# A change to a kernel

A Trainium2 kernel in raw Bass. Each change is traced through the code before it is run; then its result is given, and at the end why.

## The kernel

This version passes the check below. Parts that the changes do not touch are left out, as marked.

~~~python
from contextlib import ExitStack
import numpy as np
import concourse.bass as bass
from concourse import mybir
ALU=mybir.AluOpType; ACT=mybir.ActivationFunctionType; AX=mybir.AxisListType
F32=mybir.dt.float32; I32=mybir.dt.int32; U32=mybir.dt.uint32; BF16=mybir.dt.bfloat16
P=128; D=64; M=16384; NT=M//P; EPS=1e-5
HALVES=[(0,slice(0,D)),(1,slice(D,P))]
GI=16
AI=32
T=256; C=64; NC=T//C; LANES=2; ITERS=64//2//LANES
DECAY=-0.6065306597126334
PE_STEPS="xg proj glin vtok zz ss BKt At gtk bon G1 G2 L p2 x2 p4 x4 p8 x8 EE MKV E2 Z0 Z1 W W1T Sp0 O0 U1 Sp1 O1 U2 Sp2 O2 U3 O3 h0 yT wo".split()
ACT_STEPS="xs V th za sgt tw ta sq e1 e2 e3 lnk rn BKs Ats gts bons p2s p4s p8s EEs MKVs E2s Z0s W1Ts S1 S2 S3 Os osq lnv rstd h0s yTs".split()
DVE_STEPS="oneh sg w cs cm a kq ssm kn A R b0 B t1 kp K rk g1 g2 l o d1 d2 d4 d8 Z1 W U1 U2 U3 mu oc var on gw gb bv ob og h".split()
COLS="b_w b_a k_k k_a r_k mr mw mk mv ma mg b_w2 b_a2 nk_a".split()
A_STEPS=dict(pe="xT qkv sc PT pv oT pj".split(), act="xs xTs q ex PTs oTs".split(), dve="kb vb mx sb sm rc on h".split())
G_STEPS=dict(pe="xT hg".split(), act="xs xTs hgs".split(), dve="ms rs md rd".split())
Y_STEPS=dict(pe=["h0","h1","y0","h2","y1","h3","y2","y3"], act=[f"g{e}" for e in range(4)], dve=["b0","b1"])
NE=262144; EC=NE//P
RC=EC
CW=64; NCH=RC//CW; NB=3; FPC=2
OOB=float(1<<20)
BIG=1e30
ROW=24
KBIAS=0x20000000
LOC=11; XL=7
class Lane:
    def __init__(self,banks,pe,act,dve,first):
        self.ps=banks; self.pe=pe; self.act=act; self.dve=dve; self.first=first
def merge_at(j,half):
    start=sum(14+i for i in range(1,j))
    return (start+1+(half*(1+j)))%2
def network():
    steps=[("x",1<<b,1<<lv if lv<LOC else 0) for lv in range(1,LOC+1) for b in range(lv-1,-1,-1)]
    for j in range(1,XL+1):
        steps+=[("sign",j,0),("move",2*j-1,0)]+[("x",16<<b,0) for b in range(j-1,-1,-1)]
        steps+=[("move",2*j,0)]+[("x",1<<b,0) for b in range(LOC-1,-1,-1)]
    return steps
def prog(nc, x, embT_d, w1T_d, tb1_d, w2T_d, rows_d, proj_d, wv_d, ag_d, lora_d, bg_d, wo_d, cols_d,
         gam_d, wr_d, br_d, w1_d, b1_d, w2_d, b2_d, qkv_d, proj1_d, wg_d, att_d, lw1_d, lb1_d, lw2_d, lb2_d, fin_d, edges, out):
    with ExitStack() as ctx:
        sb=lambda n,s,d=F32: ctx.enter_context(nc.sbuf_tensor(n,s,d))
        pt=lambda n,s,d=F32: ctx.enter_context(nc.psum_tensor(n,s,d))
        sem=lambda n: ctx.enter_context(nc.semaphore(n))
        dram=lambda n,s,d=F32: nc.dram_tensor(n,s,d,kind="Internal").ap()
# ... lines 47 to 49 left out
        H=sb("h_res",[P,NT,D]); ident=sb("ident",[P,P]); ones_f=sb("ones_f",[P,P])
        A0=0; C0=12164; D0=31620; TOTAL=42300; S0=TOTAL-2*RC
        arena=sb("arena",[P,TOTAL])
        def bump(off,end):
            at=[off]
            def take(shape,dt=F32):
                n=int(np.prod(shape)); n=n if dt!=BF16 else (n+1)//2
                v=arena[:,at[0]:at[0]+n]; at[0]+=n
                assert at[0]<=end,(at[0],end)
                if dt!=F32: v=v.bitcast(dt)
                if len(shape)==2: v=v.rearrange("p (a b) -> p a b",b=shape[1])
                if len(shape)==3: v=v.rearrange("p (a b c) -> p a b c",b=shape[1],c=shape[2])
                return v
            take.at=at
            return take
        PS=[pt(f"bank{k}",[P,512]) for k in range(8)]
# ... lines 66 to 89 left out
        graw=front([P]); gx=front([P])
        lora=front([2,P]); bg=front([D]); wo=front([2,D])
        cols=front([len(COLS)]); rows=front([5,D])
        onesblk=front([P])
# ... lines 94 to 101 left out
        L=[]
        for l in range(LANES):
            B=Lane(PS[4*l:4*l+4],sem(f"pe_step_{l}"),sem(f"act_step_{l}"),sem(f"dve_step_{l}"),1); L.append(B)
            B.ld=sem(f"tokens_loaded_{l}"); B.tk=front([512],I32)
            B.oneh=front([4,T+1]).rearrange("p (v h) t -> p v h t",v=2); B.x=front([2,T]); B.h0=front([4,D]); B.th=front([T]); B.za=front([T])
            B.sg=front([2,T]); B.w=front([T]); B.a=front([T]); B.cs=front([T]); B.e1=front([T])
            B.e2=front([T]); B.e3=front([T]); B.kq=front([T]); B.kp=front([T])
            B.rk=front([T]); B.b0=front([T]); B.AR=front([4,2,D]); B.B=front([T]); B.K=front([T]); B.V=front([4,D])
            B.gt=front([4,D]); B.bon=front([4]); B.BK=front([2,4,D]); B.YA=front([4,2,D]); B.g1=front([4,2,D])
            B.g2=front([4,2,D]); B.lo=front([2,4,D]); B.pp=front([2,4,D]); B.p4=front([2,4,D]); B.p8=front([4,D])
            B.dta=front([4,D]); B.dtb=front([4,D]); B.EE=front([2,4,D]); B.E2=front([4,D]); B.Z0=front([4,2,D])
            B.Z1=front([4,2,D]); B.Wy=front([4,2,D]); B.W1T=front([4,D]); B.U=front([4,D]); B.S=front([4,D])
            B.O=front([4,D]); B.oc=front([4,D]); B.osq=front([4,D]); B.st=front([4,4]); B.yT=front([T])
            B.sq=B.osq.rearrange("p c d -> p (c d)"); B.rn=B.yT; B.cm=B.O.rearrange("p c d -> p (c d)")
        s_w=sem("weights_loaded"); s_c=sem("masks_ready"); s_cb=sem("masks_copied"); s_prep=sem("weights_ready");
        s_t=sem("table_matmul"); s_ta=sem("table_act"); s_tt=sem("table_ready"); s_out=sem("out_stored"); s_z=sem("zeros_ready"); s_g=sem("pool_chain")
        col=lambda n: cols[:,COLS.index(n):COLS.index(n)+1]
        STEPS=dict(pe=PE_STEPS,act=ACT_STEPS,dve=DVE_STEPS)
        def mk(eng,me):
            def wait(l,i,*names):
                for e,st,sm in (("pe",PE_STEPS,L[l].pe),("act",ACT_STEPS,L[l].act),("dve",DVE_STEPS,L[l].dve)):
                    at=[st.index(nm.split(":")[1]) for nm in names if nm.split(":")[0]==e]
                    if at: eng.wait_ge(sm,i*len(st)+max(at)+(2 if e=="dve" else 1))
                if me=="pe": nc.tensor.ldweights(zero_b[:,:],tile_position=(0,0))
            return wait
        def c4(t): return t.rearrange("p (c t) -> p c t",c=4)
        halves=HALVES
        s_mc=sem("layer_masks_ready")
        con=bump(D0+4400,S0)
# ... lines 131 to 136 left out
        xn=bump(C0,D0)([NT,D])
        sq=bump(C0+8192,D0)([NT,D])
        lst=sb("ln_stat",[P,4,NT])
        s_la=sem("norm_to_act"); s_lb=sem("norm_from_act"); s_lc=sem("norm_log")
        def lanes(pref,n,banks,first=0):
            return [Lane(PS[l*banks:(l+1)*banks],sem(f"{pref}_pe_{l}"),sem(f"{pref}_act_{l}"),sem(f"{pref}_dve_{l}"),first) for l in range(n)]
        big=bump(A0,C0); xTa=big([NT//2,P])
        take=bump(C0+8192,D0)
        GC=NT//2; lgs=take([GC,8]); t8=take([GC,8]); q0=take([GC,8]); q1=take([GC,8]); lg2=take([GC,8])
        m1=take([GC]); m2=take([GC]); i1=take([GC]); dd0=take([GC]); w12=take([2,GC]); iom=take([8])
        wfa=take([NT+4,8]); gT=take([8,512])
        FL=[]
        for l in range(2):
            B=Lane(PS[4*l:4*l+4],None,None,None,0); FL.append(B)
# ... lines 151 to 157 left out
        AL=lanes("attn1",4,2,first=1); take=bump(C0+8192,D0)
        for B in AL:
            B.xs=take([D]); B.xT=take([P]); B.Q=take([P]); B.K=take([8,D]); B.V=take([2,D]); B.E=take([8,D])
            B.PT=take([4,P]); B.mx=take([8]); B.rs=take([8]); B.o=take([D]); B.oT=take([P])
        GL=lanes("gat",2,4,first=1); take=bump(C0+8192,D0)
        for B in GL:
            B.xs=take([4,D]); B.xT=take([512]); B.tm=take([4,16])
        YL=lanes("ffn1",2,4,first=1); take=bump(D0,D0+5130)
        for B in YL:
# ... lines 167 to 170 left out
        def need(eng,B,steps,i,*names,gate=False):
            for e,sm in (("pe",B.pe),("act",B.act),("dve",B.dve)):
                at=[steps[e].index(nm.split(":")[1]) for nm in names if nm.split(":")[0]==e]
                if at: eng.wait_ge(sm,i*len(steps[e])+max(at)+1+(B.first if e=="dve" else 0))
        def ended(eng,L,steps,iters):
            for B in L:
                for e,sm in (("pe",B.pe),("act",B.act),("dve",B.dve)):
                    eng.wait_ge(sm,iters*len(steps[e])+(B.first if e=="dve" else 0))
        def four(t): return t.rearrange("p (a b) -> p a b",a=4)
        fin=sb("final_rows",[P,3,16])
        GT=32; NG=NT//GT
        fa_=bump(C0,C0+8192)
        FS=[]
        for k in range(2):
            F=Lane(None,None,None,None,0); FS.append(F)
# ... lines 186 to 196 left out
        x4=xTd.rearrange("(n p) t -> p n t",p=D); y4=yd.rearrange("(n p) (q f) -> p n q f",p=P,q=2)
        @block.sync
        def _(sp):
# ... lines 200 to 224 left out
            for l in range(LANES):
                sp.wait_ge(L[l].ld,16*(ITERS+1))
                sp.wait_ge(L[l].dve,ITERS*len(DVE_STEPS)+1); sp.wait_ge(L[l].pe,ITERS*len(PE_STEPS)); sp.wait_ge(L[l].act,ITERS*len(ACT_STEPS))
            for dst,src in [(fgam,gam_d),(fwr,wr_d),(fbr,br_d),(fw1,w1_d),(fb1,b1_d),(fw2,w2_d)]:
                sp.dma_start(dst,src).then_inc(s_fw,16)
# ... lines 230 to 254 left out
            with sp.Fori(0,GI) as i:
                for l in range(2):
                    need(sp,GL[l],G_STEPS,i,"act:xTs")
                    sp.dma_start(x4[:,bass.ds(i*2+l,1),:],GL[l].xT[0:D].unsqueeze(1)).then_inc(s_xst[l],16)
                    need(sp,GL[l],G_STEPS,i,"dve:rd")
                    sp.dma_start(t4[:,bass.ds((i*2+l)*4,4),:],nodeG[:,bass.ds((i*2+l)*4,4),:]).then_inc(s_tst[l],16)
            ended(sp,GL,G_STEPS,GI)
            for l in range(2): sp.wait_ge(s_xst[l],16*GI); sp.wait_ge(s_tst[l],16*GI)
            def y_load(i):
                for l in range(2):
                    if i: need(sp,YL[l],Y_STEPS,i-1,"pe:h3")
                    sp.dma_start(YL[l].xT[0:D].unsqueeze(1),x4[:,i*2+l:i*2+l+1,:]).then_inc(s_xld[l],16)
            def y_store(i):
                for q in range(2):
                    for l in range(2):
                        need(sp,YL[l],Y_STEPS,i,f"dve:b{q}")
                        sp.dma_start(y4[:,(i*2+l)*4:(i*2+l)*4+4,q,:],four(YL[l].ys[:,q,:])).then_inc(s_yst[q][l],16)
# ... lines 272 to 283 left out
            def y_in(i,first):
                for b in range(2):
                    if not first: sp.wait_ge(s_yu,2*i+b-1)
                    sp.dma_start(yb[b],yv[:,bass.ds((i*2+b)*8,8),:]).then_inc(s_yl[b],16)
# ... lines 288 to 294 left out
        def _(pool):
            G=nc.gpsimd; n=[0]
            def lk(ins):
                n[0]+=1; ins.then_inc(s_g,1); pool.wait_ge(s_g,n[0])
# ... lines 299 to 307 left out
            pool.wait_ge(s_mc,1)
            lk(G.memset(wo[:,:,:],0.0)); G.memset(lora[:,:,:],0.0).then_inc(s_z,1)
            pool.wait_ge(s_z,1)
            lk(G.iota(ip_i[:,:],pattern=[[P,2]],base=0,channel_multiplier=1))
# ... lines 312 to 323 left out
            for l in range(LANES): pool.wait_ge(L[l].ld,16*(ITERS+1))
            for l in range(LANES): pool.wait_ge(L[l].dve,ITERS*len(DVE_STEPS)+1); pool.wait_ge(L[l].pe,ITERS*len(PE_STEPS)); pool.wait_ge(L[l].act,ITERS*len(ACT_STEPS))
            G.memset(zfill,0.0).then_inc(s_zf,1)
            pool.wait_ge(s_i2,1)
# ... lines 328 to 355 left out
        def _(pe):
# ... lines 357 to 367 left out
            def it(i):
                def step(fn):
                    for l in range(LANES):
                        B=L[l]
                        r=fn(l,B,lambda *n: wait(l,i,*n))
                        r.then_inc(B.pe,1)
                def xg(l,B,w):
                    w("dve:oneh")
                    for v in range(2):
                        for a,(_,s) in enumerate(halves): r=mm(B.ps[0][s,:].rearrange("p (h t) -> p h t",h=2),tab[:,v,0:D],B.oneh[:,v,:,1-a:T+1-a],v==0,v==1)
                    return r
                step(xg)
                def proj(l,B,w):
                    w("act:xs")
                    for q in range(4):
                        for h,s in halves: r=mm(B.ps[q//2][s,(q%2)*T:(q%2+1)*T],wx[:,q,:],B.x[:,h,:])
                    return r
                step(proj)
                def glin(l,B,w):
                    r=mm(B.ps[2][:,:],gx,B.x.rearrange("p h t -> p (h t)"))
                    return r
                step(glin)
                def vtok(l,B,w):
                    for c in range(4):
                        for h,s in halves: r=mm(B.ps[3][s,c*D:(c+1)*D],B.x[:,h,c*D:(c+1)*D],vx)
                    return r
                step(vtok)
                def zz(l,B,w):
                    w("act:th","act:za")
                    mm(B.ps[1][:,0:T],lora[:,0,:],B.th[:,:]); return mm(B.ps[1][:,T:2*T],lora[:,1,:],B.za[:,:])
                step(zz)
                def ss(l,B,w):
                    w("act:sq","act:sgt")
                    return mm(B.ps[2][:,0:T],onesblk[:,:],B.sq[:,:])
                step(ss)
                def each(o,a,b,l,B):
                    for c in range(4):
                        for h,s in halves:
                            r=mm(o(c)[s],a(c)[s],b(c)[s])
                    return r
                def BKt(l,B,w):
                    w("act:tw","act:ta","dve:B","dve:K")
                    each(lambda c:B.ps[1][:,c*D:(c+1)*D],lambda c:B.B[:,c*D:(c+1)*D],lambda c:idh,l,B)
                    return each(lambda c:B.ps[1][:,T+c*D:T+(c+1)*D],lambda c:B.K[:,c*D:(c+1)*D],lambda c:idh,l,B)
                step(BKt)
                def At(l,B,w):
                    w("act:V","dve:A")
                    return each(lambda c:B.ps[3][:,c*D:(c+1)*D],lambda c:B.AR[:,c,0,:],lambda c:idh,l,B)
                step(At)
                def gtk(l,B,w):
                    w("dve:sg","dve:ssm")
                    for c in range(4):
                        for h,s in halves:
                            r=mm(B.ps[2][s,T+c*D:T+(c+1)*D],B.sg[:,h,c*D:(c+1)*D],bg[:,:])
                    return r
                step(gtk)
                def bon(l,B,w):
                    w("dve:rk","act:Ats")
                    for c in range(4):
                        for h,s in halves:
                            r=mm(B.ps[3][s,T+c:T+c+1],B.rk[s,c*D:(c+1)*D],col("r_k")[s])
                    return r
                step(bon)
                def G1(l,B,w):
                    w("dve:kq","dve:R","dve:rk")
                    return each(lambda c:B.ps[0][:,c*P:(c+1)*P],lambda c:B.B[:,c*D:(c+1)*D],lambda c:B.AR[:,c,:,:].rearrange("p a b -> p (a b)"),l,B)
                step(G1)
                def G2(l,B,w):
                    w("dve:ssm","act:gts")
                    return each(lambda c:B.ps[2][:,c*P:(c+1)*P],lambda c:B.K[:,c*D:(c+1)*D],lambda c:B.AR[:,c,:,:].rearrange("p a b -> p (a b)"),l,B)
                step(G2)
                def Lm(l,B,w):
                    w("act:BKs")
                    return each(lambda c:B.ps[1][:,c*D:(c+1)*D],lambda c:B.AR[:,c,0,:],lambda c:B.B[:,c*D:(c+1)*D],l,B)
                step(Lm)
                def p2(l,B,w):
                    w("dve:g1","dve:l","act:Ats","act:bons")
                    each(lambda c:B.ps[3][:,c*D:(c+1)*D],lambda c:B.g1[:,c,0,:],lambda c:B.lo[:,0,c,:],l,B)
                    return each(lambda c:B.ps[3][:,T+c*D:T+(c+1)*D],lambda c:B.lo[:,0,c,:],lambda c:B.g1[:,c,0,:],l,B)
                step(p2)
                def x2(l,B,w):
                    w("act:p2s","dve:d1")
                    return each(lambda c:B.ps[0][:,c*D:(c+1)*D],lambda c:B.pp[:,0,c,:],lambda c:B.dta[:,c,:],l,B)
                step(x2)
                def p4(l,B,w):
                    w("dve:g2")
                    each(lambda c:B.ps[2][:,c*D:(c+1)*D],lambda c:B.pp[:,1,c,:],lambda c:B.pp[:,0,c,:],l,B)
                    return each(lambda c:B.ps[2][:,T+c*D:T+(c+1)*D],lambda c:B.pp[:,0,c,:],lambda c:B.pp[:,1,c,:],l,B)
                step(p4)
                def x4(l,B,w):
                    w("act:p4s","dve:d2")
                    return each(lambda c:B.ps[0][:,T+c*D:T+(c+1)*D],lambda c:B.p4[:,0,c,:],lambda c:B.dtb[:,c,:],l,B)
                step(x4)
                def p8(l,B,w):
                    w("dve:o")
                    return each(lambda c:B.ps[1][:,c*D:(c+1)*D],lambda c:B.p4[:,1,c,:],lambda c:B.p4[:,0,c,:],l,B)
                step(p8)
                def x8(l,B,w):
                    w("act:p8s","dve:d4")
                    return each(lambda c:B.ps[1][:,T+c*D:T+(c+1)*D],lambda c:B.p8[:,c,:],lambda c:B.dta[:,c,:],l,B)
                step(x8)
                def EE(l,B,w):
                    w("dve:d8","act:p2s")
                    each(lambda c:B.ps[3][:,c*D:(c+1)*D],lambda c:B.dtb[:,c,:],lambda c:B.lo[:,1,c,:],l,B)
                    return each(lambda c:B.ps[3][:,T+c*D:T+(c+1)*D],lambda c:B.lo[:,1,c,:],lambda c:B.dtb[:,c,:],l,B)
                step(EE)
                def MKV(l,B,w):
                    return each(lambda c:B.ps[0][:,c*D:(c+1)*D],lambda c:B.g2[:,c,0,:],lambda c:B.V[:,c,:],l,B)
                step(MKV)
                def E2(l,B,w):
                    w("act:EEs","act:MKVs")
                    return each(lambda c:B.ps[0][:,T+c*D:T+(c+1)*D],lambda c:B.EE[:,0,c,:],lambda c:B.EE[:,1,c,:],l,B)
                step(E2)
                f2=lambda t: (lambda c: t[:,c,:,:].rearrange("p a b -> p (a b)"))
                def Z0(l,B,w):
                    w("act:MKVs")
                    return each(lambda c:B.ps[2][:,c*P:(c+1)*P],lambda c:B.dtb[:,c,:],f2(B.YA),l,B)
                step(Z0)
                def Z1(l,B,w):
                    w("act:Z0s","act:E2s")
                    return each(lambda c:B.ps[1][:,c*P:(c+1)*P],lambda c:B.E2[:,c,:],f2(B.Z0),l,B)
                step(Z1)
                def Wf(l,B,w):
                    w("dve:Z1")
                    return each(lambda c:B.ps[3][:,c*P:(c+1)*P],lambda c:B.EE[:,1,c,:],f2(B.Z1),l,B)
                step(Wf)
                def W1T(l,B,w):
                    w("dve:W")
                    return each(lambda c:B.ps[0][:,c*D:(c+1)*D],lambda c:B.Wy[:,c,1,:],lambda c:idh,l,B)
                step(W1T)
                uu=lambda B,c: (B.Wy[:,0,0,:] if c==0 else B.U[:,c,:])
                for c in range(4):
                    if c:
                        def U(l,B,w):
                            w("act:W1Ts",f"act:S{c}")
                            for h,s in halves: r=mm(B.ps[2][s,c*D:(c+1)*D],B.W1T[s,c,:],B.S[s,c,:])
                            return r
                        step(U)
                    if c<3:
                        def Sp(l,B,w):
                            if c: w(f"dve:U{c}")
                            for h,s in halves:
                                o=B.ps[1][s,c*D:(c+1)*D]
                                mm(o,B.BK[s,0,c,:],uu(B,c)[s],True,False)
                                r=mm(o,B.BK[s,1,c,:],B.V[s,c,:],False,c==0)
                                if c: r=mm(o,idh[s],B.S[s,c,:],False,True)
                            return r
                        step(Sp)
                    def Oc(l,B,w):
                        if c==3: w("dve:U3")
                        for h,s in halves:
                            o=B.ps[3][s,c*D:(c+1)*D]
                            mm(o,B.g1[s,c,1,:],uu(B,c)[s],True,False)
                            r=mm(o,B.g2[s,c,1,:],B.V[s,c,:],False,c==0)
                            if c: r=mm(o,B.AR[s,c,1,:],B.S[s,c,:],False,True)
                        return r
                    step(Oc)
                def h0(l,B,w):
                    for t in range(4):
                        for v in range(2):
                            r=mm(B.ps[1][:,T+t*D:T+(t+1)*D],B.oneh[:,v,t//2,1+(t%2)*P:1+(t%2)*P+P],tab[:,v,D:2*D],v==0,v==1)
                    return r
                step(h0)
                def yT(l,B,w):
                    w("dve:og")
                    return each(lambda c:B.ps[2][:,T+c*D:T+(c+1)*D],lambda c:B.oc[:,c,:],lambda c:idh,l,B)
                step(yT)
                def wof(l,B,w):
                    w("act:yTs")
                    for t in range(2):
                        r=mm(B.ps[0][:,T+t*P:T+(t+1)*P],B.yT[:,t*P:(t+1)*P],wo[:,:,:].rearrange("p h d -> p (h d)"))
                    return r
                step(wof)
            idh=i64
            with pe.Fori(0,ITERS) as i:
                it(i)
            for l in range(LANES): pe.wait_ge(L[l].dve,ITERS*len(DVE_STEPS)+1)
            pe.wait_ge(s_mc,1); pe.wait_ge(s_fw,16*10)
            def turned(g):
                pe.wait_ge(s_xn,g//8+1)
                if g>=2: pe.wait_ge(s_xs,g-1)
                for u in range(4): r=nc.tensor.transpose(PS[g%2][:,u*P:(u+1)*P],xn[:,8*g+2*u:8*g+2*u+2,:].rearrange("p a d -> p (a d)"),ident[:,:])
                r.then_inc(s_xt,1)
            def logits(g):
                pe.wait_ge(s_xs,g+1)
                for u in range(4):
                    for l,s in HALVES: r=mm(PS[(2,6)[g//8]+l][:,(4*(g%8)+u)*8:(4*(g%8)+u+1)*8],xTa[s,4*g+u,:],fwr[s,:])
                r.then_inc(s_lg,1)
# ... lines 556 to 568 left out
            LAST=8*NK
            def hidden(l,n):
                B=FL[l]; s=HALVES[l][1]
                if n>=2: pe.wait_ge(B.ge,n-1)
                mm(B.ps[n%2][:,:],fw1[s,n%8,:],xTa[s,4*(n//8):4*(n//8)+4,:].rearrange("p u t -> p (u t)")).then_inc(B.h,1)
            def expert(l,n):
                B=FL[l]; e=n%8; k=n//8; q=e//2; m=5*k+(0,1,3,4)[q]
                if e%2==0:
                    if q<2 and k: pe.wait_ge(B.mu,4*k-1+q)
                    if q==2: pe.wait_ge(B.mu,4*k+2)
                    if q==3: pe.wait_ge(B.ha,k) if k else pe.wait_ge(B.mu,1)
                pe.wait_ge(B.ge,n+1)
                mm(B.ps[2+m%2][HALVES[(e%2)^l][1],:],fw2[:,e,:],B.hT[:,n%2,:]).then_inc(B.y,1)
            def back(l,k):
                B=FL[l]; m=5*(k+1)+2
                pe.wait_ge(B.ad,3*k+3); pe.wait_ge(B.mu,4*k+5 if k+1<NK else 4*NK)
                for u in range(4): r=mm(B.ps[2+m%2][:,u*D:(u+1)*D],B.acc[:,k%2,u*P:(u+1)*P],i2)
                r.then_inc(B.bk,1)
# ... lines 587 to 597 left out
            with pe.Fori(0,AI) as i:
                def step(fn,*names):
                    for B in AL:
                        need(pe,B,A_STEPS,i,*names)
                        fn(B).then_inc(B.pe,1)
                def xT(B):
                    pe.wait_ge(B.dve,i*len(A_STEPS["dve"])+1)
                    return mm(B.ps[0][0:D,0:P],B.xs,ident[:,:])
                step(xT,"act:xs")
                def qkv(B):
                    for h,s in HALVES:
                        w=slice(h*D,(h+1)*D)
                        mm(B.ps[0][s,P:P+D],aw[0:D+1,0:D],B.xT[0:D+1,w])
                        mm(B.ps[0][s,P+D:2*P],aw[0:D+1,D:2*D],B.xT[0:D+1,w])
                        for _,s2 in HALVES: r=mm(B.ps[0][s2,2*P+h*D:2*P+(h+1)*D],B.xT[0:D+1,w],aw[0:D+1,2*D:3*D])
                    return r
                step(qkv,"act:xTs")
                step(lambda B: mm(B.ps[1][:,:],B.Q,B.K.rearrange("p h j -> p (h j)")),"act:q","dve:kb")
                def PT(B):
                    for g in range(4): r=mm(B.ps[1][:,g*P:(g+1)*P],B.E[:,2*g:2*g+2,:].rearrange("p a b -> p (a b)"),ident[:,:])
                    return r
                step(PT,"act:ex","dve:sb")
                def pv(B):
                    for h,s in HALVES:
                        for g in range(4):
                            r=mm(B.ps[0][s,384+g*16:384+(g+1)*16],B.PT[:,g,h*D:(h+1)*D],B.V[:,h,g*16:(g+1)*16])
                    return r
# ... lines 625 to 628 left out
            with pe.Fori(0,GI) as i:
                def step(fn,*names):
                    for B in GL:
                        need(pe,B,G_STEPS,i,*names)
                        fn(B).then_inc(B.pe,1)
                def xT(B):
                    for t in range(4): r=mm(B.ps[0][0:D,t*P:(t+1)*P],B.xs[:,t,:],ident[:,:])
                    return r
                step(xT,"act:xs")
                def hg(B):
                    for t in range(4): r=mm(B.ps[1][:,t*16:(t+1)*16],B.xT[0:D,t*P:(t+1)*P],gw[0:D])
                    return r
# ... lines 641 to 643 left out
                def h(e,B): return mm(B.ps[e%2][:,:],lw1[0:D,e,:],B.xT[0:D])
                def y(e,B):
                    for t in range(4): r=mm(four(B.ps[2+e//2][:,:])[:,t,(e%2)*D:(e%2+1)*D],B.hT[:,e%2,t*P:(t+1)*P],lw2[:,e,:])
                    return r
# ... lines 648 to 663 left out
        def _(act):
            A=nc.scalar
# ... lines 666 to 676 left out
            def it(i):
                def step(fn,*need):
                    for l in range(LANES):
                        wait(l,i,*need)
                        fn(L[l]).then_inc(L[l].act,1)
                for l in range(LANES):
                    wait(l,i,"dve:oneh")
                    act.dma_start(L[l].tk[:,:],xr[bass.ds((i+1)*LANES+l,1),:].broadcast_to((P,512))).then_inc(L[l].ld,16)
                step(lambda B:A.copy(B.x.rearrange("p h t -> p (h t)"),B.ps[0][:,:]),"pe:xg")
                step(lambda B:A.copy(B.V[:,:,:],c4(B.ps[3][:,0:T])),"pe:vtok")
                step(lambda B:A.activation(B.th[:,:],B.ps[1][:,0:T],ACT.Tanh),"pe:proj")
                step(lambda B:A.copy(B.za[:,:],B.ps[1][:,T:2*T]),"pe:proj")
                step(lambda B:A.activation(B.sg[:,:,:],B.ps[2][:,:].rearrange("p (h t) -> p h t",h=2),ACT.Tanh,scale=0.5),"pe:glin")
                step(lambda B:A.activation(B.w[:,:],B.ps[1][:,0:T],ACT.Tanh,scale=0.5,bias=col("b_w2")),"pe:zz")
                step(lambda B:A.activation(B.a[:,:],B.ps[1][:,T:2*T],ACT.Tanh,scale=0.5,bias=col("b_a2")),"pe:zz")
                step(lambda B:A.activation(B.sq[:,:],B.ps[0][:,T:2*T],ACT.Square,scale=col("k_k")),"pe:proj")
                step(lambda B:A.activation(B.e1[:,:],B.cs[:,:],ACT.Exp),"dve:cs")
                step(lambda B:A.activation(B.e2[:,:],B.cm[:,:],ACT.Exp),"dve:cm")
                step(lambda B:A.activation(B.e3[:,:],B.cs[:,:],ACT.Exp,scale=-1.0),"dve:cs")
                step(lambda B:A.activation(B.rn[:,:],B.b0[:,:],ACT.Ln,scale=float(2**30)),"dve:ssm")
                step(lambda B:A.activation(B.rn[:,:],B.rn[:,:],ACT.Exp,scale=-0.5,bias=lnb[:,0:1]),"act:lnk")
                step(lambda B:A.copy(B.BK[:,:,:,:],B.ps[1][:,:].rearrange("p (k c t) -> p k c t",k=2,c=4)),"pe:BKt")
                step(lambda B:A.copy(B.YA[:,:,1,:],c4(B.ps[3][:,0:T])),"pe:At")
                step(lambda B:A.copy(B.gt[:,:,:],c4(B.ps[2][:,T:2*T])),"pe:gtk")
                step(lambda B:A.copy(B.bon[:,:],B.ps[3][:,T:T+4]),"pe:bon")
                step(lambda B:A.copy(B.pp[:,:,:,:],B.ps[3][:,:].rearrange("p (k c t) -> p k c t",k=2,c=4)),"pe:p2")
                step(lambda B:A.copy(B.p4[:,:,:,:],B.ps[2][:,:].rearrange("p (k c t) -> p k c t",k=2,c=4)),"pe:p4")
                step(lambda B:A.copy(B.p8[:,:,:],c4(B.ps[1][:,0:T])),"pe:p8")
                step(lambda B:A.copy(B.EE[:,:,:,:],B.ps[3][:,:].rearrange("p (k c t) -> p k c t",k=2,c=4)),"pe:EE")
                step(lambda B:A.copy(B.YA[:,:,0,:],c4(B.ps[0][:,0:T])),"pe:MKV")
                step(lambda B:A.copy(B.E2[:,:,:],c4(B.ps[0][:,T:2*T])),"pe:E2")
                step(lambda B:A.copy(B.Z0[:,:,:,:],B.ps[2][:,:].rearrange("p (c a t) -> p c a t",a=2,c=4)),"pe:Z0")
                step(lambda B:A.copy(B.W1T[:,:,:],c4(B.ps[0][:,0:T])),"pe:W1T")
                for c in range(3):
                    step(lambda B:A.activation(B.S[:,c+1,:],B.ps[1][:,c*D:(c+1)*D],ACT.Copy,scale=B.e1[:,(c+1)*D-1:(c+1)*D]),f"pe:Sp{c}")
                step(lambda B:A.copy(B.O[:,:,:],c4(B.ps[3][:,0:T])),"pe:O3")
                step(lambda B:A.activation(B.osq[:,:,:],B.oc[:,:,:],ACT.Square),"dve:oc")
                step(lambda B:A.activation(B.st[:,:,2],B.st[:,:,1],ACT.Ln,scale=1.0/D,bias=lnb[:,1:2]),"dve:var")
                step(lambda B:A.activation(B.st[:,:,3],B.st[:,:,2],ACT.Exp,scale=-0.5),"act:lnv")
                step(lambda B:A.copy(B.h0[:,:,:],c4(B.ps[1][:,T:2*T])),"pe:h0")
                step(lambda B:A.copy(B.yT[:,:],B.ps[2][:,T:2*T]),"pe:yT")
            with act.Fori(0,ITERS) as i:
                it(i)
            for l in range(LANES): act.wait_ge(L[l].dve,ITERS*len(DVE_STEPS)+1)
            for l in range(LANES): act.wait_ge(L[l].ld,16*(ITERS+1))
            nl=[0]
            def norm_act(k):
                for c in range(2):
                    h=slice(c*D,(c+1)*D)
                    nl[0]+=1; act.wait_ge(s_la,nl[0])
                    A.activation(sq[:,h,:],xn[:,h,:],ACT.Square).then_inc(s_lb,1)
                    nl[0]+=1; act.wait_ge(s_la,nl[0])
                    A.activation(lst[:,2,h],lst[:,1,h],ACT.Ln,scale=1.0/D,bias=eps[:,0:1]).then_inc(s_lc,1)
                    act.wait_ge(s_lc,nl[0]//2)
                    A.activation(lst[:,3,h],lst[:,2,h],ACT.Exp,scale=-0.5).then_inc(s_lb,1)
            norm_act(0); norm_act(1)
            act.wait_ge(s_fw,16*10)
            for g in range(NK):
                act.wait_ge(s_xt,g+1)
                A.activation(xTa[:,4*g:4*g+4,:].rearrange("p u t -> p (u t)"),PS[g%2][:,:],ACT.Identity,scale=fgam[:,0:1],bias=fgam[:,1:2]).then_inc(s_xs,1)
            for c in range(2):
                act.wait_ge(s_gd,c+1)
                A.activation(dd0,dd0,ACT.Tanh,scale=0.5).then_inc(s_gt,1)
                for b in range(4*c,4*c+4):
                    act.wait_ge(s_wt,b+1)
                    A.copy(gT[:,b,:],PS[(4,5,0,1)[b%4]][:,:]).then_inc(s_ws,1)
            for n in range(8*NK):
                for B in FL:
# ... lines 745 to 750 left out
            with act.Fori(0,AI) as i:
                def step(fn,*names):
                    for l,B in enumerate(AL):
                        need(act,B,A_STEPS,i,*names)
                        fn(B,l).then_inc(B.act,1)
                def xs(B,l):
                    return A.copy(B.xs.unsqueeze(1),xn[:,bass.ds(i*4+l,1),:])
                step(xs)
                step(lambda B,l:A.copy(B.xT[0:D],B.ps[0][0:D,0:P]),"pe:xT")
                def q(B,l):
                    A.copy(B.Q[0:D,0:D],B.ps[0][0:D,P:P+D]); return A.copy(B.Q[D:P,D:P],B.ps[0][D:P,P:P+D])
                step(q,"pe:qkv")
                step(lambda B,l:A.activation(B.E,B.E,ACT.Exp,scale=8**-0.5),"dve:sb")
                step(lambda B,l:A.copy(B.PT.rearrange("p a b -> p (a b)"),B.ps[1][:,:]),"pe:PT")
                step(lambda B,l:A.copy(B.oT[0:D],B.ps[0][0:D,0:P]),"pe:oT")
            ended(act,AL,A_STEPS,AI)
            norm_act(3)
            def gat(i,first):
                def step(fn,*names):
                    for l,B in enumerate(GL):
                        need(act,B,G_STEPS,i,*names)
                        fn(B,l).then_inc(B.act,1)
                step(lambda B,l:A.copy(B.xs,xn[:,bass.ds((i*2+l)*4,4),:]))
                def xTs(B,l):
                    if not first: act.wait_ge(s_xst[l],16*i)
                    return A.copy(B.xT[0:D],B.ps[0][0:D,:])
                step(xTs,"pe:xT")
                def hgs(B,l):
                    return A.copy(nodeG[:,bass.ds((i*2+l)*4,4),0:16],B.ps[1][:,0:D].rearrange("p (t f) -> p t f",t=4))
                step(hgs,"pe:hg")
            gat(0,True)
# ... lines 782 to 796 left out
            for g in range(NG):
                F=FS[g%2]
# ... lines 799 to 807 left out
        def _(dve):
            V=nc.vector; n=[0]
            def lk(ins):
                n[0]+=1; ins.then_inc(s_v,1); dve.wait_ge(s_v,n[0])
# ... lines 812 to 841 left out
            for q,m in enumerate(["mr","mk","mw","ma"]):
                V.tensor_scalar(wx[:,q,:],raw[:,q,:],col(m),None,ALU.mult)
            V.tensor_scalar(vx,vraw[:,:],col("mv"),None,ALU.mult)
            V.tensor_scalar(cols[:,11:13],cols[:,0:2],0.5,None,ALU.mult)
            V.tensor_scalar(col("nk_a"),col("k_a"),-1.0,1.0,ALU.mult,ALU.add)
            lk(V.tensor_scalar(gx,graw,col("mg"),None,ALU.mult))
            V.tensor_tensor(wx[0:D],raw[0:D],wx[0:D],ALU.subtract)
            V.tensor_tensor(vx[0:D],vraw[0:D],vx[0:D],ALU.subtract)
            lk(V.tensor_tensor(gx[0:D],graw[0:D],gx[0:D],ALU.subtract))
            dve.wait_ge(s_t,2)
            bc=lambda r: rows[:,r,:].unsqueeze(1).broadcast_to((P,2,D))
            h0=tab[:,:,D:2*D]; xl=tab[:,:,0:D]
            lk(V.tensor_tensor(h0,L[0].ps[1][:,0:2*D].rearrange("p (v d) -> p v d",v=2),bc(0),ALU.add))
            def norm(dst,k):
                lk(V.tensor_reduce(tst[:,2:4],h0,AX.X,ALU.add))
                lk(V.tensor_scalar(tst[:,2:4],tst[:,2:4],1.0/D,None,ALU.mult))
                lk(V.tensor_tensor(dst,h0,tst[:,2:4].unsqueeze(2).broadcast_to((P,2,D)),ALU.subtract))
                lk(V.tensor_tensor(tm[:,:,:],dst,dst,ALU.mult))
                lk(V.tensor_reduce(tst[:,2:4],tm[:,:,:],AX.X,ALU.add))
                V.tensor_scalar(tst[:,2:4],tst[:,2:4],1.0/D,EPS,ALU.mult,ALU.add).then_inc(s_tv,1)
                dve.wait_ge(s_ta,3+2*k)
                lk(V.tensor_tensor(dst,dst,tst[:,0:2].unsqueeze(2).broadcast_to((P,2,D)),ALU.mult))
            norm(h0,0)
            lk(V.tensor_tensor(h0,h0,bc(1),ALU.mult))
            lk(V.tensor_tensor(h0,h0,bc(2),ALU.add))
            norm(xl,1)
            V.tensor_copy(tst[:,0:1],ip[:,0:1]).then_inc(L[0].dve,1)
# ... lines 869 to 873 left out
            NET=network(); at=[0]; hold=[0.0]; src=[0]; PASS=8
            thf=thr[:,:].bitcast(F32)
            def exchange(d,up):
                x,y=K[src[0]],K[1-src[0]]
                if not up:
                    x,y=(t.rearrange("p (b w d) -> p b w d",w=2,d=d) for t in (x,y))
                    V.tensor_tensor(y[:,:,0,:],x[:,:,0,:],x[:,:,1,:],ALU.min)
                    lk(V.tensor_tensor(y[:,:,1,:],x[:,:,0,:],x[:,:,1,:],ALU.max))
                else:
                    x,y=(t.rearrange("p (g u b w d) -> p g u b w d",u=2,b=up//(2*d),w=2,d=d) for t in (x,y))
                    for u in range(2):
                        V.tensor_tensor(y[:,:,u,:,0,:],x[:,:,u,:,0,:],x[:,:,u,:,1,:],ALU.max if u else ALU.min)
                        last=V.tensor_tensor(y[:,:,u,:,1,:],x[:,:,u,:,0,:],x[:,:,u,:,1,:],ALU.min if u else ALU.max)
                    lk(last)
            def below(t0,n,w,keys,c,out):
                lk(V.tensor_tensor(c,keys,thf[:,t0:t0+n].unsqueeze(2).broadcast_to((P,n,w)),ALU.is_lt))
                lk(V.tensor_reduce(out[:,t0:t0+n],c,AX.X,ALU.add))
            def sort_step():
                k=at[0]; at[0]+=1
                if k<len(NET):
                    kind,d,up=NET[k]
                    if kind=="x":
                        if NET[k-1][0]=="move": dve.wait_ge(s_sl,16*NET[k-1][1])
                        exchange(d,up); src[0]=1-src[0]
                    elif kind=="sign":
                        lk(V.tensor_scalar(K[1-src[0]],K[src[0]],sgm[:,d:d+1],None,ALU.mult)); src[0]=1-src[0]
                    else:
                        assert src[0]==merge_at((d+1)//2,(d+1)%2)
                        V.tensor_copy(rowbase[:,:],rowp_f[:,:]).then_inc(s_sd,1)
                        src[0]=1-src[0]
                elif k==len(NET):
                    assert src[0]==0
                    lk(V.tensor_copy(piv[:,:],K[0].rearrange("p (j k) -> p j k",k=64)[:,:,0]))
                    V.tensor_copy(rowbase[:,:],rowp_f[:,:]).then_inc(s_sd,1)
                elif k<=len(NET)+PASS:
                    t=(k-len(NET)-1)*NT//PASS; n=NT//PASS
                    dve.wait_ge(s_fr,32)
                    below(t,n,P,frow[:,:].unsqueeze(1).broadcast_to((P,n,P)),K[1].rearrange("p (t w) -> p t w",w=P),r1)
                elif k==len(NET)+PASS+1:
                    lk(V.tensor_scalar(r1[:,:],r1[:,:],-1.0,0.0,ALU.add,ALU.max))
                    V.tensor_copy(idx1[:,:],r1[:,:]).then_inc(s_i2,1)
            SORT=len(NET)+PASS+2
            clock=[0.0]
            def burst(i,t,most):
                now=i*ITER_US+t
                while most and at[0]<SORT and now>=hold[0]:
                    kind=NET[at[0]][0] if at[0]<len(NET) else "move" if at[0]==len(NET) else "x"
                    sort_step(); most-=1; now+=2.5
                    if kind=="move": hold[0]=now+ROUND_US
            ITER_US=104.0; ROUND_US=26.0
            dve.wait_ge(s_key,1)
            def it(i):
                def step(fn,*need):
                    for l in range(LANES):
                        wait(l,i,*need)
                        fn(L[l],l).then_inc(L[l].dve,1)
                def oneh(B,l):
                    dve.wait_ge(B.ld,16*i+16)
                    V.tensor_scalar(B.oneh[:,0,:,1:T+1],B.tk.rearrange("p (h t) -> p h t",h=2),ip[:,0:1],None,ALU.is_equal)
                    return V.tensor_scalar(B.oneh[:,1,:,1:T+1],B.tk.rearrange("p (h t) -> p h t",h=2),ip[:,1:2],None,ALU.is_equal)
                step(oneh); burst(i,2.0,9)
                step(lambda B,l:V.tensor_scalar(B.sg[:,:,:],B.sg[:,:,:],0.5,0.5,ALU.mult,ALU.add),"act:sgt")
                step(lambda B,l:V.tensor_scalar(B.w[:,:],B.w[:,:],DECAY/2,DECAY/2,ALU.mult,ALU.add),"act:tw")
                step(lambda B,l:V.tensor_tensor_scan(B.cs[:,:],flag[:,:],B.w[:,:],0.0,ALU.mult,ALU.add),"dve:w")
                step(lambda B,l:V.tensor_tensor(B.cm[:,:],B.cs[:,:],B.w[:,:],ALU.subtract),"dve:cs")
                step(lambda B,l:V.tensor_scalar(B.a[:,:],B.a[:,:],0.5,0.5,ALU.mult,ALU.add),"act:ta")
                step(lambda B,l:V.tensor_scalar(B.kq[:,:],B.ps[0][:,T:2*T],col("k_k"),None,ALU.mult),"act:sq")
                step(lambda B,l:V.tensor_scalar(B.b0[:,:],B.ps[2][:,0:T],1e-24,None,ALU.max),"pe:ss"); burst(i,31.0,1)
                step(lambda B,l:V.tensor_tensor(B.kq[:,:],B.kq[:,:],B.rn[:,:],ALU.mult),"act:rn","dve:kq")
                step(lambda B,l:V.scalar_tensor_tensor(out=B.AR[:,:,0,:],in0=c4(B.kq),scalar=-1.0,in1=c4(B.e2),op0=ALU.mult,op1=ALU.mult),"dve:kn","act:e2")
                step(lambda B,l:V.tensor_tensor(B.AR[:,:,1,:],c4(B.ps[0][:,0:T]),c4(B.e1),ALU.mult),"act:e1")
                step(lambda B,l:V.tensor_tensor(B.b0[:,:],B.kq[:,:],B.a[:,:],ALU.mult),"act:lnk","dve:a")
                step(lambda B,l:V.tensor_tensor(B.B[:,:],B.b0[:,:],B.e3[:,:],ALU.mult),"act:e3","dve:b0")
                step(lambda B,l:V.tensor_scalar(B.kp[:,:],B.a[:,:],col("k_a"),col("nk_a"),ALU.mult,ALU.add))
                step(lambda B,l:V.tensor_tensor(B.kp[:,:],B.ps[0][:,T:2*T],B.kp[:,:],ALU.mult),"dve:t1")
                step(lambda B,l:V.tensor_tensor(B.K[:,:],B.kp[:,:],B.e3[:,:],ALU.mult),"dve:kp")
                step(lambda B,l:V.tensor_tensor(B.rk[:,:],B.ps[0][:,0:T],B.kp[:,:],ALU.mult)); burst(i,41.0,3)
                v3=lambda t: t.rearrange("p (c a t) -> p c a t",a=2,c=4)
                step(lambda B,l:V.tensor_tensor(B.g1[:,:,:,:],v3(B.ps[0][:,:]),r4(mg1[:,:,:],0),ALU.mult),"pe:G1")
                step(lambda B,l:V.tensor_tensor(B.g2[:,:,:,:],v3(B.ps[2][:,:]),r4(mg2[:,:,:],0),ALU.mult),"pe:G2")
                step(lambda B,l:V.tensor_tensor(B.lo[:,0,:,:],c4(B.ps[1][:,0:T]),r4(ml[:,0,:],0),ALU.mult),"pe:L")
                step(lambda B,l:V.tensor_tensor(B.lo[:,1,:,:],c4(B.ps[1][:,0:T]),r4(ml[:,1,:],0),ALU.mult))
                step(lambda B,l:V.tensor_tensor(B.dta[:,:,:],B.g1[:,:,0,:],r4(i64[:,:],0),ALU.add),"dve:g1")
                step(lambda B,l:V.tensor_tensor(B.dtb[:,:,:],c4(B.ps[0][:,0:T]),B.dta[:,:,:],ALU.add),"pe:x2","dve:d1")
                step(lambda B,l:V.tensor_tensor(B.dta[:,:,:],c4(B.ps[0][:,T:2*T]),B.dtb[:,:,:],ALU.add),"pe:x4","dve:d2")
                step(lambda B,l:V.tensor_tensor(B.dtb[:,:,:],c4(B.ps[1][:,T:2*T]),B.dta[:,:,:],ALU.add),"pe:x8","dve:d4"); burst(i,66.0,3)
                step(lambda B,l:V.tensor_tensor(B.Z1[:,:,:,:],v3(B.ps[1][:,:]),B.Z0[:,:,:,:],ALU.add),"pe:Z1")
                step(lambda B,l:V.tensor_tensor(B.Wy[:,:,:,:],v3(B.ps[3][:,:]),B.Z1[:,:,:,:],ALU.add),"pe:W","dve:Z1")
                for c in range(1,4):
                    step(lambda B,l:V.tensor_tensor(B.U[:,c,:],B.ps[2][:,c*D:(c+1)*D],B.Wy[:,c,0,:],ALU.add),f"pe:U{c}","dve:W")
                step(lambda B,l:V.tensor_reduce(B.st[:,:,0],B.O[:,:,:],AX.X,ALU.add),"act:Os")
                def oc(B,l):
                    return V.scalar_tensor_tensor(out=B.oc[:,:,:],in0=s4(B.st[:,:,0]),scalar=-1.0/D,in1=B.O[:,:,:],op0=ALU.mult,op1=ALU.add)
                step(oc,"dve:mu")
                def var(B,l):
                    return V.tensor_reduce(B.st[:,:,1],B.osq[:,:,:],AX.X,ALU.add)
                step(var,"act:osq")
                step(lambda B,l:V.tensor_tensor(B.oc[:,:,:],B.oc[:,:,:],s4(B.st[:,:,3]),ALU.mult),"act:rstd")
                step(lambda B,l:V.tensor_tensor(B.oc[:,:,:],B.oc[:,:,:],r4(rows[:,3,:],0),ALU.mult),"dve:on")
                step(lambda B,l:V.tensor_tensor(B.oc[:,:,:],B.oc[:,:,:],r4(rows[:,4,:],0),ALU.add),"dve:gw")
                step(lambda B,l:V.tensor_tensor(B.O[:,:,:],B.V[:,:,:],s4(B.bon[:,:]),ALU.mult),"act:bons")
                step(lambda B,l:V.tensor_tensor(B.oc[:,:,:],B.oc[:,:,:],B.O[:,:,:],ALU.add),"dve:gb","dve:bv")
                step(lambda B,l:V.tensor_tensor(B.oc[:,:,:],B.oc[:,:,:],B.gt[:,:,:],ALU.mult),"dve:ob"); burst(i,97.0,1)
                step(lambda B,l:V.tensor_tensor(H[:,bass.ds((i*LANES+l)*4,4),:].rearrange("p (h t) d -> p h t d",t=2),B.ps[0][:,T:2*T].rearrange("p (t h d) -> p h t d",t=2,h=2),B.h0[:,:,:].rearrange("p (h t) d -> p h t d",t=2),ALU.add),"pe:wo","act:h0s")
            for i in range(ITERS): it(i)
            while at[0]<SORT: sort_step()
            for l in range(LANES):
                dve.wait_ge(L[l].ld,16*(ITERS+1))
                dve.wait_ge(L[l].pe,ITERS*len(PE_STEPS)); dve.wait_ge(L[l].act,ITERS*len(ACT_STEPS)); dve.wait_ge(L[l].dve,ITERS*len(DVE_STEPS)+1)
            lk(V.memset(eps[:,:],EPS))
            dve.wait_ge(s_mc,1)
            lk(V.tensor_copy(iot[:,:],iot_i[:,:]))
            nl=[0]; nb=[0]
            def norm(src,dst,each=None):
                for c in range(2):
                    h=slice(c*D,(c+1)*D); row=lambda k: lst[:,k,h].unsqueeze(2).broadcast_to((P,D,D))
                    lk(V.tensor_reduce(lst[:,0,h],src[:,h,:],AX.X,ALU.add))
                    V.scalar_tensor_tensor(out=dst[:,h,:],in0=row(0),scalar=-1.0/D,in1=src[:,h,:],op0=ALU.mult,op1=ALU.add).then_inc(s_la,1)
                    nl[0]+=1; nb[0]+=1; dve.wait_ge(s_la,nl[0]); dve.wait_ge(s_lb,nb[0])
                    V.tensor_reduce(lst[:,1,h],sq[:,h,:],AX.X,ALU.add).then_inc(s_la,1)
                    nl[0]+=1; nb[0]+=1; dve.wait_ge(s_lb,nb[0])
                    last=V.tensor_tensor(dst[:,h,:],dst[:,h,:],row(3),ALU.mult)
                    if each is None: lk(last)
                    else: last.then_inc(each,1); dve.wait_ge(each,c+1)
# ... lines 998 to 1024 left out
            def result(l,k):
                B=FL[l]; m=5*(k+1)+2; v=H[:,8*k:8*k+8,:].rearrange("p (u a) d -> p u a d",a=2)[:,:,l,:]
                dve.wait_ge(B.bk,k+1)
                V.tensor_tensor(v,v,B.ps[2+m%2][:,0:256].rearrange("p (u d) -> p u d",u=4),ALU.add).then_inc(B.ha,1)
# ... lines 1029 to 1109 left out
                def step(fn,*names):
                    for l,B in enumerate(AL):
                        need(dve,B,A_STEPS,i,*names)
                        fn(B,l).then_inc(B.dve,1)
                step(lambda B,l:V.tensor_tensor(B.K,B.ps[0][:,P+D:2*P].unsqueeze(1).broadcast_to((P,8,D)),h8(hmask),ALU.mult),"act:q")
                def vb(B,l):
                    v=lambda t: t.rearrange("p (g e d) -> p g e d",g=8,e=2)
                    return V.tensor_tensor(v(B.V.rearrange("p w f -> p (w f)")),v(B.ps[0][:,2*P:3*P]),vmask.unsqueeze(1).unsqueeze(3).broadcast_to((P,8,2,8)),ALU.mult)
# ... lines 1118 to 1123 left out
                def hh(B,l):
                    v=H[:,bass.ds(i*4+l,1),:]
                    return V.tensor_tensor(v,v,B.ps[0][:,448:512].unsqueeze(1),ALU.add)
# ... lines 1127 to 1131 left out
                def step(fn,*names):
                    for l,B in enumerate(GL):
                        need(dve,B,G_STEPS,i,*names)
                        if not names[1:]: dve.wait_ge(B.dve,i*len(G_STEPS["dve"])+1)
                        fn(B,l).then_inc(B.dve,1)
# ... lines 1137 to 1145 left out
            def bias1(i):
                for q in range(2):
                    for l,B in enumerate(YL):
                        if i: dve.wait_ge(s_yst[q][l],16*i)
                        need(dve,B,Y_STEPS,i,f"pe:y{2*q+1}")
                        v=lambda t: t.rearrange("p (t f) -> p t f",t=4)
                        V.tensor_tensor(v(B.ys[:,q,:]),v(B.ps[2+q][:,:]),b4(lb2[:,2*q:2*q+2,:].rearrange("p a b -> p (a b)")),ALU.add).then_inc(B.dve,1)
# ... lines 1153 to 1213 left out
            for g in range(NG):
                F=FS[g%2]; ts=slice(g*GT,(g+1)*GT)
                E=ends[:,ts,:]; G4=nodeG[:,ts,:]
# ... lines 1217 to 1270 left out
_NAMES="x embT w1T tb1 w2T rows proj wv ag lora bg wo cols gam wr br w1 b1 w2 b2 qkv proj1 wg att lw1 lb1 lw2 lb2 fin edges".split()
def kernel(**q):
# ... lines 1273 to 1285 left out
        proj=_np.stack([g['W_r'],g['W_k'],g['A_w'],g['A_a']],1),wv=two(g['W_v']),ag=g['A_g'],
# ... lines 1287 to 1294 left out
    for name in _NAMES:
        v = _np.ascontiguousarray(ins[name])
        arrays[f"in_{name}_dram"] = v
        args.append(nc.dram_tensor(f"in_{name}_dram", v.shape, _mybir.dt.from_np(v.dtype), kind="ExternalInput").ap())
    args.append(nc.dram_tensor("out_dram", (16384, 64), _mybir.dt.float32, kind="ExternalOutput").ap())
# ... lines 1300 to 1303 left out
~~~

## The check

Each version is built for the chip and then run in the instruction-level simulator with its race detector on. The run must end, and the outputs must be finite and agree with the reference within bounds. A version can fail by a data race, a semaphore race, a deadlock, NaN or inf, wrong values, a read of memory that it has not written, or a refusal by the build. The simulator fills memory that was never written with NaN and refuses most reads of bytes that still belong to an earlier tile.

## Change 1, to the kernel above

~~~diff
--- before.py
+++ after.py
@@ -10,8 +10,8 @@
 AI=32
 T=256; C=64; NC=T//C; LANES=2; ITERS=64//2//LANES
 DECAY=-0.6065306597126334
-PE_STEPS="xg proj glin vtok zz ss BKt At gtk bon G1 G2 L p2 x2 p4 x4 p8 x8 EE MKV E2 Z0 Z1 W W1T Sp0 O0 U1 Sp1 O1 U2 Sp2 O2 U3 O3 h0 yT wo".split()
-ACT_STEPS="xs V th za sgt tw ta sq e1 e2 e3 lnk rn BKs Ats gts bons p2s p4s p8s EEs MKVs E2s Z0s W1Ts S1 S2 S3 Os osq lnv rstd h0s yTs".split()
+PE_STEPS="xg proj glin vtok zz ss BKt At G1 G2 L p2 x2 p4 x4 p8 x8 EE MKV E2 Z0 Z1 W W1T Sp0 O0 U1 Sp1 O1 U2 Sp2 O2 U3 O3 bon gtk h0 yT wo".split()
+ACT_STEPS="xs V th za sgt tw ta sq e1 e2 e3 lnk rn BKs Ats p2s p4s p8s EEs MKVs E2s Z0s W1Ts S1 S2 S3 Os osq lnv rstd bons gts h0s yTs".split()
 DVE_STEPS="oneh sg w cs cm a kq ssm kn A R b0 B t1 kp K rk g1 g2 l o d1 d2 d4 d8 Z1 W U1 U2 U3 mu oc var on gw gb bv ob og h".split()
 COLS="b_w b_a k_k k_a r_k mr mw mk mv ma mg b_w2 b_a2 nk_a".split()
 A_STEPS=dict(pe="xT qkv sc PT pv oT pj".split(), act="xs xTs q ex PTs oTs".split(), dve="kb vb mx sb sm rc on h".split())
@@ -414,26 +414,12 @@
                     w("act:V","dve:A")
                     return each(lambda c:B.ps[3][:,c*D:(c+1)*D],lambda c:B.AR[:,c,0,:],lambda c:idh,l,B)
                 step(At)
-                def gtk(l,B,w):
-                    w("dve:sg","dve:ssm")
-                    for c in range(4):
-                        for h,s in halves:
-                            r=mm(B.ps[2][s,T+c*D:T+(c+1)*D],B.sg[:,h,c*D:(c+1)*D],bg[:,:])
-                    return r
-                step(gtk)
-                def bon(l,B,w):
-                    w("dve:rk","act:Ats")
-                    for c in range(4):
-                        for h,s in halves:
-                            r=mm(B.ps[3][s,T+c:T+c+1],B.rk[s,c*D:(c+1)*D],col("r_k")[s])
-                    return r
-                step(bon)
                 def G1(l,B,w):
                     w("dve:kq","dve:R","dve:rk")
                     return each(lambda c:B.ps[0][:,c*P:(c+1)*P],lambda c:B.B[:,c*D:(c+1)*D],lambda c:B.AR[:,c,:,:].rearrange("p a b -> p (a b)"),l,B)
                 step(G1)
                 def G2(l,B,w):
-                    w("dve:ssm","act:gts")
+                    w("dve:ssm","dve:sg")
                     return each(lambda c:B.ps[2][:,c*P:(c+1)*P],lambda c:B.K[:,c*D:(c+1)*D],lambda c:B.AR[:,c,:,:].rearrange("p a b -> p (a b)"),l,B)
                 step(G2)
                 def Lm(l,B,w):
@@ -441,7 +427,7 @@
                     return each(lambda c:B.ps[1][:,c*D:(c+1)*D],lambda c:B.AR[:,c,0,:],lambda c:B.B[:,c*D:(c+1)*D],l,B)
                 step(Lm)
                 def p2(l,B,w):
-                    w("dve:g1","dve:l","act:Ats","act:bons")
+                    w("dve:g1","dve:l","act:Ats")
                     each(lambda c:B.ps[3][:,c*D:(c+1)*D],lambda c:B.g1[:,c,0,:],lambda c:B.lo[:,0,c,:],l,B)
                     return each(lambda c:B.ps[3][:,T+c*D:T+(c+1)*D],lambda c:B.lo[:,0,c,:],lambda c:B.g1[:,c,0,:],l,B)
                 step(p2)
@@ -522,6 +508,18 @@
                             if c: r=mm(o,B.AR[s,c,1,:],B.S[s,c,:],False,True)
                         return r
                     step(Oc)
+                def bon(l,B,w):
+                    for c in range(4):
+                        for h,s in halves:
+                            r=mm(B.ps[2][s,c:c+1],B.rk[s,c*D:(c+1)*D],col("r_k")[s])
+                    return r
+                step(bon)
+                def gtk(l,B,w):
+                    for c in range(4):
+                        for h,s in halves:
+                            r=mm(B.ps[2][s,T+c*D:T+(c+1)*D],B.sg[:,h,c*D:(c+1)*D],bg[:,:])
+                    return r
+                step(gtk)
                 def h0(l,B,w):
                     for t in range(4):
                         for v in range(2):
@@ -697,8 +695,6 @@
                 step(lambda B:A.activation(B.rn[:,:],B.rn[:,:],ACT.Exp,scale=-0.5,bias=lnb[:,0:1]),"act:lnk")
                 step(lambda B:A.copy(B.BK[:,:,:,:],B.ps[1][:,:].rearrange("p (k c t) -> p k c t",k=2,c=4)),"pe:BKt")
                 step(lambda B:A.copy(B.YA[:,:,1,:],c4(B.ps[3][:,0:T])),"pe:At")
-                step(lambda B:A.copy(B.gt[:,:,:],c4(B.ps[2][:,T:2*T])),"pe:gtk")
-                step(lambda B:A.copy(B.bon[:,:],B.ps[3][:,T:T+4]),"pe:bon")
                 step(lambda B:A.copy(B.pp[:,:,:,:],B.ps[3][:,:].rearrange("p (k c t) -> p k c t",k=2,c=4)),"pe:p2")
                 step(lambda B:A.copy(B.p4[:,:,:,:],B.ps[2][:,:].rearrange("p (k c t) -> p k c t",k=2,c=4)),"pe:p4")
                 step(lambda B:A.copy(B.p8[:,:,:],c4(B.ps[1][:,0:T])),"pe:p8")
@@ -713,6 +709,8 @@
                 step(lambda B:A.activation(B.osq[:,:,:],B.oc[:,:,:],ACT.Square),"dve:oc")
                 step(lambda B:A.activation(B.st[:,:,2],B.st[:,:,1],ACT.Ln,scale=1.0/D,bias=lnb[:,1:2]),"dve:var")
                 step(lambda B:A.activation(B.st[:,:,3],B.st[:,:,2],ACT.Exp,scale=-0.5),"act:lnv")
+                step(lambda B:A.copy(B.bon[:,:],B.ps[2][:,0:4]),"pe:bon","pe:gtk")
+                step(lambda B:A.copy(B.gt[:,:,:],c4(B.ps[2][:,T:2*T])),"pe:gtk")
                 step(lambda B:A.copy(B.h0[:,:,:],c4(B.ps[1][:,T:2*T])),"pe:h0")
                 step(lambda B:A.copy(B.yT[:,:],B.ps[2][:,T:2*T]),"pe:yT")
             with act.Fori(0,ITERS) as i:
~~~

### Trace

1. Hunks in order.
 - Hunk 1: `PE_STEPS` moves `gtk` and `bon` from after `At` to after `O3`, now as `bon gtk`. `ACT_STEPS` moves `gts bons` from after `Ats` to after `rstd`, now as `bons gts`. List lengths stay the same.
 - Hunk 2: the two early PE bodies are removed. `G2` waits on `dve:sg` in place of `act:gts`.
 - Hunk 3: `p2` drops `act:bons`.
 - Hunk 4: `bon` and `gtk` are added after the scan loop without waits. `bon` now writes `ps[2][s,c:c+1]` instead of bank 3; `gtk` writes `ps[2]` columns 256..511.
 - Hunk 5: the early ACT copies are removed.
 - Hunk 6: the ACT copies come after `rstd`. `bons` reads `ps[2][:,0:4]` and waits on `pe:bon` and `pe:gtk`; `gts` reads `ps[2][:,T:2*T]` and waits on `pe:gtk`.
 - The DVE code and `DVE_STEPS` are unchanged.

2. Counts. PE by index: xg 0, At 7, G1 8, G2 9, U3 32, O3 33, bon 34, gtk 35, h0 36, yT 37, wo 38, so 39 names. The code issues `step(Oc)` for c=3, then `step(bon)`, `step(gtk)`, `step(h0)`, which matches. ACT: Ats 14, p2s 15, rstd 29, bons 30, gts 31, h0s 32, yTs 33, so 34 names, and the code has the same order. DVE: 40 names, with bv 36, ob 37, og 38, h 39. Each wait names the increment it intends. The end waits of 39, 34 and 40 per trip hold.

3. Removed waits on PE. The old `gtk` waited on `dve:sg` and `dve:ssm`; `G2` now has both. The old `bon` waited on `dve:rk`, which `G1` keeps, and on `act:Ats`, which `p2` keeps. Does `G2` overwrite bank 2 too early? Its earlier readers are ACT `sgt` (the glin result) and DVE `b0` (the ss result). `ss` waits on `act:sgt` and `G2` on `dve:ssm`, and B.K (15) lies below rk (16). Nothing is exposed. `p2` overwrites bank 3, whose last reader is ACT `Ats`; that wait stays.

4. New `bon` in bank 2. Could it hit a live read? Trip 0, lane 0: U1..U3 write `ps[2]` columns 64..255, and DVE reads each slice. The last DVE read is `U3`, and `Oc` at c==3 waits on `dve:U3`, value 0+29+2=31. PE issues `bon` after that. ACT's earlier reader `Z0s` is covered by `w("act:Z0s",...)` in `Z1`. Columns 0..3 and 256..511 therefore hold nothing needed. At a middle trip, i=8, the wait is 320+31, with the same relation; at i=15 it is 600+31.

5. Accumulation bits. `mm` for `bon` and `gtk` uses its default flags, as single matmuls elsewhere do. The open groups of the scan are in banks 1 and 3 and end with `O3`. Clearing bits in bank 2 affects no partial sum, so this is harmless.

6. Operand lifetimes. `B.sg` must survive until `gtk`. Its next writer is ACT `sgt` at trip i+1, which waits on `pe:glin` of i+1, a later count on the same PE semaphore. `B.rk` is next written by DVE in trip i+1, after waits that need PE's `ss` of i+1. Both reads are finished by then. `rk` and `sg` are front buffers separate from `O`, `oc`, `sq` and `yT`.

7. ACT `bons` against PE in bank 2. With both `bon` and `gtk` awaited, PE is past its bank 2 writes. The next PE instruction, `h0`, goes to bank 1 columns 256..511; bank 1 is read by ACT `S1..S3`, and `U3` has waited on `act:S3`. The next PE write to bank 2 is `yT`, with the wait `w("dve:og")`. Whether `dve:og` implies that `gts` has finished reading bank 2 depends on DVE.

8. Consumers on DVE. The `bv` step is `V.tensor_tensor(B.O...,B.V...,s4(B.bon...))` with `"act:bons"`. In trip 0 that is ACT semaphore >= 31. The `ob` step waits on `"dve:gb","dve:bv"`. The `og` step is `V.tensor_tensor(B.oc[:,:,:],B.oc[:,:,:],B.gt[:,:,:],ALU.mult)` with `"dve:ob"` alone. Who orders the write of `B.gt`? ACT `gts` is index 31, so its completion brings the semaphore to 32. Before the change gts was 15 and bons 16, so the wait on bons (17) also covered gts. With `bons gts`, the value 31 is reached before `gts` has run.

9. Does another path close it? DVE waits between bons and og for lane 0 are: bv lane 0 (ACT lane 0 >= 31), bv lane 1 (ACT lane 1 >= 31), then the dve waits of ob and og. ACT issues bons lane 0, bons lane 1, gts lane 0, gts lane 1. Lane 1's bons precedes gts lane 0, so it does not cover it. Earlier DVE waits, `act:rstd` and `act:osq`, are lower still. The only wait above gts is `"pe:wo","act:h0s"` in `h`, after og. `burst(i,97.0,1)` comes after og as well. No edge runs from ACT's write of `B.gt` to DVE's read, in any trip: at i=8 DVE waits for 272+31 while gts ends at 272+32.

10. The second half. PE `yT` waits on `dve:og` (trip 0: 40), which by step 9 does not imply gts. `yT` writes `ps[2][:,T+c*D...]`, the columns ACT `gts` reads. That is an unordered write against a read in one bank. The Trainium skill's page "PSUM — Partial Sum Buffer" says two engines in the same bank and quadrant at once collide and asks for semaphore guarding by bank. Nothing guards this pair either.

11. Could timing hide it? bv and ob for two lanes stand between, so `gts` probably lands first and the values may well be right. Engines synchronise only through semaphores, and a detector of unordered accesses needs no overlap in time. From trip 1 on, a read that won the race would take the previous trip's gate; in trip 0 it would take unwritten bytes.

12. Next-trip reuse: ACT `gts` at i+1 waits on `pe:gtk` of i+1, which follows `yT` of trip i, which waited on og of trip i. That direction is ordered. There is no wait cycle either: gtk needs no ACT step beyond those already met, bons needs gtk, bv needs bons, yT needs og.

13. Weighing. Waits, counts, bank reuse and accumulation all hold except one relation: swapping `gts` behind `bons` removed the implied cover of `B.gt`. The missing edge exists on every schedule, first at trip 0 with DVE `og` against ACT `gts`, then PE `yT` against ACT `gts` in bank 2. Wrong values or NaN would need unfavourable timing and rank below. The forecast is a data race.

Verdict before the run: it fails with a data race (chance of passing: 4 in 100).

### Result

The version failed with a data race.

~~~text
RaceCondition: Single-core race (core 0)
READ(arena) without proper synchronization with prior op WRITE(arena) which is Activation instruction #72, but this READ is only synchronized with Activation instructions through #71.
Prior Instruction I-11506 : ACT TensorCopy wait:S[pe_step_0]>=R[Activation_tmp_11499] out=[dt.float32@arena_set+11231:[[42300, 128], [1, 256]]] in=[dt.float32@bank2_set+256:[[512, 128], [1, 256]]]  update:S[act_step_0]++1
Current Instruction I-13321 : DVE TensorTensor wait:S[dve_step_0]>=39 out=[dt.float32@arena_set+19171:[[42300, 128], [1, 256]]] in=[dt.float32@arena_set+19171:[[42300, 128], [1, 256]], dt.float32@arena_set+11231:[[42300, 128], [1, 256]]] op=AluOpType.mult  update:S[dve_step_0]++1
~~~

## Trying a fix

Steps 8 to 10 found this fault: I-11506, waiting on `pe_step_0`, is lane 0's `gts`; I-13321, waiting for `dve_step_0` 39, is `og`. Coverage through ACT #71 fits lane 1's `bons` preceding #72. `og` must await `gts`, which also guards `yT`.

~~~diff
--- before.py
+++ after.py
@@ -972,5 +972,5 @@
                 step(lambda B,l:V.tensor_tensor(B.O[:,:,:],B.V[:,:,:],s4(B.bon[:,:]),ALU.mult),"act:bons")
                 step(lambda B,l:V.tensor_tensor(B.oc[:,:,:],B.oc[:,:,:],B.O[:,:,:],ALU.add),"dve:gb","dve:bv")
-                step(lambda B,l:V.tensor_tensor(B.oc[:,:,:],B.oc[:,:,:],B.gt[:,:,:],ALU.mult),"dve:ob"); burst(i,97.0,1)
+                step(lambda B,l:V.tensor_tensor(B.oc[:,:,:],B.oc[:,:,:],B.gt[:,:,:],ALU.mult),"dve:ob","act:gts"); burst(i,97.0,1)
                 step(lambda B,l:V.tensor_tensor(H[:,bass.ds((i*LANES+l)*4,4),:].rearrange("p (h t) d -> p h t d",t=2),B.ps[0][:,T:2*T].rearrange("p (t h d) -> p h t d",t=2,h=2),B.h0[:,:,:].rearrange("p (h t) d -> p h t d",t=2),ALU.add),"pe:wo","act:h0s")
             for i in range(ITERS): it(i)
~~~

With `act:gts`, `og` in trip 0 waits for `act_step_0` 32, which only the end of `gts` reaches. PE `yT` already waits for `dve:og`, so its write to bank 2 follows the read by `gts`. No count changes. `gts` needs only `gtk`, which PE issues before `yT`, so no cycle of waits arises. The remaining risk is a second fault in the moved `bon` and `gtk`, hidden behind the first; the printed waits show none. Chance of passing: 92 in 100.

The patched version passed the check.

The run confirms that `"act:gts"` on `og` removes the reported race and that no other check then fails; the patched version was not run on a chip. The patch cures the fault: `og` now waits for the write it reads, and `yT` follows through `dve:og`. It keeps the whole change and adds no order beyond that data dependence. The printed code shows no other missing wait.

## Why change 1 failed

A wait on an engine's step semaphore, which each step of that engine raises by one in order, covers the steps up to its count and, by itself, nothing issued later. This follows from the code's step lists, and a skill page adds that engines run independently and only semaphores order them. Before the change, `gts` was index 15 and `bons` 16, so the wait of `bv` on `bons` also protected the read of `B.gt` in `og`. A chip is exposed too: DVE may read an old gate, and `yT` may meet `gts` in one bank. Whether timing hides this was not run.

The trace in hindsight. Steps 8 and 9 decided it, and their counts hold on recount, as do the 39, 34 and 40 names of step 2. One name in step 3 is loose: the DVE reader of the `ss` result in bank 2 is the step `ssm` (index 7), which writes the tensor `B.b0`; the step `b0` (index 11) does not read bank 2. The conclusion there stands, since `G2` waits on `dve:ssm`.

Step 5 rested on the left-out body of `mm` for its flags. Step 11's "unwritten bytes" in trip 0 is a guess, since the lines defining `front` and the early arena writes are left out.

The first result settles the missing edge on `B.gt`. It does not report step 10's pair, PE `yT` against ACT `gts`; that follows from the code, and the patched version closes it through `og`. Its pass also bears out, for the checker, the moved matmuls and their use of bank 2.

To carry over. When two steps on one counting semaphore swap places, list every consumer that waited only on the later one and recount whether its wait still covers the other, including waits that reach another engine through that consumer.
